# Phase 4 hidden activations: int16 quantisation, DMA transpose and group scales spread through DRAM in place of TensorE transposes

A Trainium2 kernel in Tile, reviewed for correctness before it was run.

## The reference

~~~python
import numpy as np
import jax
import jax.numpy as jnp
def _softmax(x, axis=-1):
    return jax.nn.softmax(x, axis=axis)
def _gelu(x):
    return jax.nn.gelu(x, approximate=True)
def _silu(x):
    return jax.nn.silu(x)
def _sigmoid(x):
    return jax.nn.sigmoid(x)
def _layernorm(x, axis=-1, eps=1e-05):
    m = jnp.mean(x, axis=axis, keepdims=True)
    v = jnp.var(x, axis=axis, keepdims=True)
    return (x - m) / jnp.sqrt(v + eps)
def _scatter_add(tgt, idx, src, axis=0):
    return tgt.at[idx].add(src)
def _segment_sum(src, seg, n):
    return jax.ops.segment_sum(src, seg, n)
kernel_name = 'mk_flamingo_gated_d2_seqx_r4_423b48'
def setup_inputs(seed: int=0):
    np.random.seed(seed)
    _w = jnp.asarray
    def _rec_inputs():
        import jax
        import jax.numpy as jnp
        _rk = jax.random.key(seed)
        x = 0.0003765 + 1 * jax.random.normal(jax.random.fold_in(_rk, 1), (8, 256, 512), jnp.float32)
        _lenS = 256 - jax.random.randint(jax.random.fold_in(_rk, 7), (8,), 0, max(1, 256 // 4) + 1, jnp.int32)
        _lenS2 = 256 - jax.random.randint(jax.random.fold_in(_rk, 8), (8,), 0, max(1, 256 // 4) + 1, jnp.int32)
        _ctx_2048P = jax.random.normal(jax.random.fold_in(_rk, 11), (8, 16, 512), jnp.float32)
        _ctx_2048c = jax.random.dirichlet(jax.random.fold_in(_rk, 511), 0.3 * jnp.ones((16,), jnp.float32), (8, 256))
        _ctx_2048t = jnp.einsum('bsk,bkd->bsd', _ctx_2048c, _ctx_2048P)
        _ctx_2048t = _ctx_2048t * jax.lax.rsqrt(jnp.mean(jnp.square(_ctx_2048t)) + 1e-12) * 0.953939
        ctx_2048 = -0.000292821 + 1.00034 * (_ctx_2048t + 0.3 * jax.random.normal(jax.random.fold_in(_rk, 611), (8, 256, 512), jnp.float32))
        _validS = jnp.arange(256)[None, :] < _lenS[:, None]
        _validS2 = jnp.arange(256)[None, :] < _lenS2[:, None]
        _causal = jnp.tril(jnp.ones((256, 256), dtype=bool))
        mask_BxS2_bk0 = jnp.logical_not(jnp.broadcast_to(_validS2[:, :], (8, 256)))
        _g = jax.random.normal(jax.random.fold_in(_rk, 9001), (2, 2), jnp.float32)
        _g = jnp.sign(_g) * jnp.maximum(jnp.abs(_g), 1.0) + (_g == 0) * 1.0
        g_xattn = _g[0]
        g_ffn = _g[1]
        return (x, ctx_2048, mask_BxS2_bk0, g_xattn, g_ffn)
    x, ctx_2048, mask_BxS2_bk0, g_xattn, g_ffn = _rec_inputs()
    def _L0_xattn_setup():
        import jax, jax.numpy as jnp
        import numpy as np
        key = jax.random.key(seed)
        k1, k2, k3, k4, k5 = jax.random.split(key, 5)
        B, D_MODEL, L = (2, 256, 512)
        HEAD_DIM = 8
        H = D_MODEL // HEAD_DIM
        return {'k': jax.random.normal(k1, (B, D_MODEL, L), dtype=jnp.float32), 'v': jax.random.normal(k2, (B, D_MODEL, L), dtype=jnp.float32), 'q': jax.random.normal(k3, (B, D_MODEL, L), dtype=jnp.float32), 'ssm_kernel': jax.random.normal(k4, (H, L), dtype=jnp.float32), 'D': jax.random.normal(k5, (H,), dtype=jnp.float32), 'head_dim': HEAD_DIM}
    _L0_xattn_all = _L0_xattn_setup()
    _L0_xattn_in = {k: v for k, v in _L0_xattn_all.items() if k in ('ssm_kernel', 'D')}
    del _L0_xattn_all
    def _L0_ffn_setup():
        import jax, jax.numpy as jnp
        import numpy as np
        D_MODEL = 512
        HIDDEN = 1408
        BATCH, SEQ = (4, 512)
        def _activation_quant(x):
            scale = 127.0 / jnp.clip(jnp.max(jnp.abs(x), axis=-1, keepdims=True), 1e-05, None)
            xq = jnp.clip(jnp.round(x * scale), -128.0, 127.0) / scale
            return x + jax.lax.stop_gradient(xq - x)
        def _weight_quant(w):
            scale = 1.0 / jnp.clip(jnp.mean(jnp.abs(w)), 1e-05, None)
            wq = jnp.clip(jnp.round(w * scale), -1.0, 1.0) / scale
            return w + jax.lax.stop_gradient(wq - w)
        def _bitlinear(x, w):
            return jnp.einsum('bsi,oi->bso', _activation_quant(x), _weight_quant(w))
        key = jax.random.key(seed)
        kx, k1, k2, k3 = jax.random.split(key, 4)
        x = jax.random.normal(kx, (BATCH, SEQ, D_MODEL), dtype=jnp.float32)
        w1 = jax.random.normal(k1, (HIDDEN, D_MODEL), dtype=jnp.float32) * 0.02
        w2 = jax.random.normal(k2, (HIDDEN, D_MODEL), dtype=jnp.float32) * 0.02
        w3 = jax.random.normal(k3, (D_MODEL, HIDDEN), dtype=jnp.float32) * 0.02
        return {'x': x, 'w1': w1, 'w2': w2, 'w3': w3}
    _L0_ffn_all = _L0_ffn_setup()
    _L0_ffn_in = {k: v for k, v in _L0_ffn_all.items() if k in ('w1', 'w2', 'w3')}
    del _L0_ffn_all
    def _L1_xattn_setup():
        import jax, jax.numpy as jnp
        import numpy as np
        key = jax.random.key(seed)
        k1, k2, k3 = jax.random.split(key, 3)
        B, S, D, M = (8, 512, 512, 128)
        hidden_states = jax.random.normal(k1, (B, S, D), dtype=jnp.float32)
        memory_tokens = jax.random.normal(k2, (B, M, D), dtype=jnp.float32)
        memory_mask = jax.random.randint(k3, (B, M), 0, 2).astype(jnp.bool_)
        return {'hidden_states': hidden_states, 'memory_tokens': memory_tokens, 'memory_mask': memory_mask}
    _L1_xattn_all = _L1_xattn_setup()
    _L1_xattn_in = {k: v for k, v in _L1_xattn_all.items() if k in ()}
    del _L1_xattn_all
    def _L1_ffn_setup():
        import jax, jax.numpy as jnp
        import numpy as np
        D_MODEL = 512
        D_FF = 2048
        GSIZE = 64
        ACT_BITS = 8
        QB = 2 ** (ACT_BITS - 1) - 1
        EPS = 1e-05
        def _ste(x, q):
            return x + jax.lax.stop_gradient(q - x)
        def _quant_weight_1b(w):
            scale = jnp.mean(jnp.abs(w))
            return _ste(w, jnp.sign(w) * scale)
        def _quant_act(x):
            shp = x.shape
            xg = x.reshape(shp[:-1] + (shp[-1] // GSIZE, GSIZE))
            s = jnp.clip(jnp.max(jnp.abs(xg), axis=-1, keepdims=True), EPS, None)
            q = jnp.round(jnp.clip(xg * (QB / s), -QB, QB)) * (s / QB)
            return _ste(x, q.reshape(shp))
        def _bitlinear(x, w):
            return _quant_act(x) @ _quant_weight_1b(w).T
        key = jax.random.key(seed)
        kx, k1, k2, k3 = jax.random.split(key, 4)
        x = jax.random.normal(kx, (4, 512, D_MODEL), dtype=jnp.float32)
        w1 = jax.random.normal(k1, (D_FF, D_MODEL), dtype=jnp.float32) * 0.02
        w2 = jax.random.normal(k2, (D_FF, D_MODEL), dtype=jnp.float32) * 0.02
        w3 = jax.random.normal(k3, (D_MODEL, D_FF), dtype=jnp.float32) * 0.02
        return {'x': x, 'w1': w1, 'w2': w2, 'w3': w3}
    _L1_ffn_all = _L1_ffn_setup()
    _L1_ffn_in = {k: v for k, v in _L1_ffn_all.items() if k in ('w1', 'w2', 'w3')}
    del _L1_ffn_all
    return {'x': x, 'ctx_2048': ctx_2048, 'mask_BxS2_bk0': mask_BxS2_bk0, 'g_xattn': g_xattn, 'g_ffn': g_ffn, 'L0_xattn_ssm_kernel': _L0_xattn_in['ssm_kernel'], 'L0_xattn_D': _L0_xattn_in['D'], 'L0_ffn_w1': _L0_ffn_in['w1'], 'L0_ffn_w2': _L0_ffn_in['w2'], 'L0_ffn_w3': _L0_ffn_in['w3'], 'L1_ffn_w1': _L1_ffn_in['w1'], 'L1_ffn_w2': _L1_ffn_in['w2'], 'L1_ffn_w3': _L1_ffn_in['w3']}
def reference(x, ctx_2048, mask_BxS2_bk0, g_xattn, g_ffn, L0_xattn_ssm_kernel, L0_xattn_D, L0_ffn_w1, L0_ffn_w2, L0_ffn_w3, L1_ffn_w1, L1_ffn_w2, L1_ffn_w3):
    import jax
    import jax.numpy as jnp
    def _L0_xattn_ref(k, v, q, ssm_kernel, D, head_dim):
        import jax, jax.numpy as jnp
        import numpy as np
        B, HD, L = k.shape
        H = HD // head_dim
        fft_size = 2 * L
        k_ = k.reshape(B, H, head_dim, L)
        v_ = v.reshape(B, H, head_dim, L)
        q_ = q.reshape(B, H, head_dim, L)
        kv = jnp.einsum('bhil,bhjl->bijhl', k_, v_)
        kv_f = jnp.fft.rfft(kv, n=fft_size)
        kernel_f = jnp.fft.rfft(ssm_kernel, n=fft_size)
        y = jnp.fft.irfft(kv_f * kernel_f, n=fft_size)[..., :L]
        out = y + kv * D[None, None, None, :, None]
        out = jnp.einsum('bijhl,bhil->bjhl', out, q_)
        out = jnp.transpose(out, (0, 2, 1, 3)).reshape(B, H * head_dim, L)
        return out.astype(k.dtype)
    def _L0_ffn_ref(x, w1, w2, w3):
        import jax, jax.numpy as jnp
        import numpy as np
        D_MODEL = 512
        HIDDEN = 1408
        BATCH, SEQ = (4, 512)
        def _activation_quant(x):
            scale = 127.0 / jnp.clip(jnp.max(jnp.abs(x), axis=-1, keepdims=True), 1e-05, None)
            xq = jnp.clip(jnp.round(x * scale), -128.0, 127.0) / scale
            return x + jax.lax.stop_gradient(xq - x)
        def _weight_quant(w):
            scale = 1.0 / jnp.clip(jnp.mean(jnp.abs(w)), 1e-05, None)
            wq = jnp.clip(jnp.round(w * scale), -1.0, 1.0) / scale
            return w + jax.lax.stop_gradient(wq - w)
        def _bitlinear(x, w):
            return jnp.einsum('bsi,oi->bso', _activation_quant(x), _weight_quant(w))
        h = jax.nn.silu(_bitlinear(x, w1)) * _bitlinear(x, w2)
        return _bitlinear(h, w3)
    def _L1_xattn_ref(hidden_states, memory_tokens, memory_mask):
        import jax, jax.numpy as jnp
        import numpy as np
        B, S, D = hidden_states.shape
        scale = 1.0 / jnp.sqrt(jnp.asarray(D, hidden_states.dtype))
        scores = jnp.einsum('bsd,bmd->bsm', hidden_states, memory_tokens) * scale
        neg_inf = jnp.asarray(-1e+30, scores.dtype)
        scores = jnp.where(memory_mask[:, None, :], scores, neg_inf)
        attn = jax.nn.softmax(scores, axis=-1)
        readout = jnp.einsum('bsm,bmd->bsd', attn, memory_tokens)
        valid_b = jnp.any(memory_mask, axis=-1)
        out = jnp.where(valid_b[:, None, None], readout, jnp.zeros_like(readout))
        return out
    def _L1_ffn_ref(x, w1, w2, w3):
        import jax, jax.numpy as jnp
        import numpy as np
        D_MODEL = 512
        D_FF = 2048
        GSIZE = 64
        ACT_BITS = 8
        QB = 2 ** (ACT_BITS - 1) - 1
        EPS = 1e-05
        def _ste(x, q):
            return x + jax.lax.stop_gradient(q - x)
        def _quant_weight_1b(w):
            scale = jnp.mean(jnp.abs(w))
            return _ste(w, jnp.sign(w) * scale)
        def _quant_act(x):
            shp = x.shape
            xg = x.reshape(shp[:-1] + (shp[-1] // GSIZE, GSIZE))
            s = jnp.clip(jnp.max(jnp.abs(xg), axis=-1, keepdims=True), EPS, None)
            q = jnp.round(jnp.clip(xg * (QB / s), -QB, QB)) * (s / QB)
            return _ste(x, q.reshape(shp))
        def _bitlinear(x, w):
            return _quant_act(x) @ _quant_weight_1b(w).T
        h = jax.nn.silu(_bitlinear(x, w1)) * _bitlinear(x, w2)
        return _bitlinear(h, w3)
    x = x + jnp.tanh(g_xattn[0]) * _L0_xattn_ref(ctx_2048, ctx_2048, _layernorm(x, axis=-1), L0_xattn_ssm_kernel, L0_xattn_D, 8)
    x = x + jnp.tanh(g_ffn[0]) * _L0_ffn_ref(_layernorm(x, axis=-1), L0_ffn_w1, L0_ffn_w2, L0_ffn_w3)
    x = x + jnp.tanh(g_xattn[1]) * _L1_xattn_ref(_layernorm(x, axis=-1), ctx_2048, mask_BxS2_bk0)
    x = x + jnp.tanh(g_ffn[1]) * _L1_ffn_ref(_layernorm(x, axis=-1), L1_ffn_w1, L1_ffn_w2, L1_ffn_w3)
    return x
_drawn_inputs = setup_inputs
def setup_inputs(seed=0):
    import zlib
    import numpy as np
    out = dict(_drawn_inputs(seed))
    spreads = {'g_ffn': (-1.0, 0.6)}
    factors = {'L0_ffn_w1': 8.0,
     'L0_ffn_w2': 8.0,
     'L0_ffn_w3': 8.0,
     'L1_ffn_w1': 8.0,
     'L1_ffn_w2': 8.0,
     'L1_ffn_w3': 8.0}
    for name, (base, spread) in spreads.items():
        noise = np.random.default_rng([zlib.crc32(name.encode()), seed]).standard_normal(out[name].shape)
        drawn = base * np.exp(spread * noise) if base else spread * noise
        out[name] = jnp.asarray(drawn.astype(out[name].dtype))
    for name, factor in factors.items():
        out[name] = (out[name] * factor).astype(out[name].dtype)
    return out
~~~

## The kernel before

This version passed the check below.

~~~python
import math
from contextlib import ExitStack
import concourse.bass as bass
import concourse.tile as tile
from concourse import mybir
from concourse.masks import make_identity
from concourse._compat import with_exitstack
F32 = mybir.dt.float32
BF16 = mybir.dt.bfloat16
F32R = mybir.dt.float32r
I8 = mybir.dt.int8
U8 = mybir.dt.uint8
AF = mybir.ActivationFunctionType
ALU = mybir.AluOpType
AX = mybir.AxisListType
PSUM = bass.MemoryType.PSUM
P = 128
B, S, L = 8, 256, 512
NT = B * S // P
NL = L // P
H, HD = 32, 8
HH = HD // 2
NPAIR = HD * (HD + 1) // 2
ND = HD // 2
HX = 2 * HD
NW = ND - 1
W0 = NW * ND
YB = 64
FF0, FF1 = 1408, 2048
NF0, NF1 = FF0 // P, FF1 // P
GS = 64
LN_EPS = 1e-5
Q_EPS = 1e-5
GRP = 4
MAGIC = 12582912.0
@with_exitstack
def flamingo_gated_kernel(
    ctx: ExitStack,
    tc: tile.TileContext,
    x: bass.AP,
    ctx_heads: bass.AP,
    ctx_t: bass.AP,
    ctx_n: bass.AP,
    mask: bass.AP,
    g_xattn: bass.AP,
    g_ffn: bass.AP,
    ssm_pad: bass.AP,
    ssm_d: bass.AP,
    w0: list,
    w1: list,
    out: bass.AP,
):
    nc = tc.nc
    const = ctx.enter_context(tc.tile_pool(name="const", bufs=1))
    small = ctx.enter_context(tc.tile_pool(name="small", bufs=3))
    ps_tr = ctx.enter_context(tc.tile_pool(name="ps_tr", bufs=2, space=PSUM))
    dram = ctx.enter_context(tc.tile_pool(name="dram", bufs=1, space=bass.MemoryType.DRAM))
    ident = const.tile([P, P], F32, name="ident")
    make_identity(nc, ident)
    ident_h = const.tile([P, P], BF16, name="ident_h")
    nc.vector.tensor_copy(ident_h, ident)
    ones = const.tile([P, P], F32, name="ones")
    nc.gpsimd.memset(ones, 1.0)
    neg_magic = const.tile([P, 1], F32, name="neg_magic")
    nc.gpsimd.memset(neg_magic, -MAGIC)
    ln_eps = const.tile([P, 1], F32, name="ln_eps")
    nc.gpsimd.memset(ln_eps, LN_EPS)
    xs = const.tile([P, NT, L], F32, name="xs")
    for t in range(NT):
        nc.scalar.dma_start(out=xs[:, t, :], in_=x[t * P : (t + 1) * P, :])
    gates_in = const.tile([P, 4], F32, name="gates_in")
    nc.gpsimd.dma_start(out=gates_in[:, 0:2], in_=g_xattn.partition_broadcast(P))
    nc.gpsimd.dma_start(out=gates_in[:, 2:4], in_=g_ffn.partition_broadcast(P))
    gates = const.tile([P, 4], F32, name="gates")
    nc.scalar.activation(gates, gates_in, AF.Tanh)
    gate_x = [gates[:, 0:1], gates[:, 1:2]]
    gate_f = [gates[:, 2:3], gates[:, 3:4]]
    wmean0 = const.tile([P, 3], F32, name="wmean0")
    wscale0 = const.tile([P, 3], F32, name="wscale0")
    wmean1 = const.tile([P, 3], F32, name="wmean1")
    gw0 = const.tile([P, 1], F32, name="gw0")
    gw1 = const.tile([P, 1], F32, name="gw1")
    def ln_stats(pool, ts):
        n = len(ts)
        mv = small.tile([P, GRP, 2], F32, tag="mv", name=f"mv_{pool.name}_{ts[0]}")
        for j, t in enumerate(ts):
            st = small.tile([P, nc.vector.BN_STATS_DIM], F32, tag="st", name="st")
            nc.vector.bn_stats(st, xs[:, t, :])
            nc.vector.bn_aggr(mv[:, j, :], st)
        std = small.tile([P, GRP], F32, tag="std", name="std")
        nc.scalar.activation(std[:, :n], mv[:, :n, 1], AF.Sqrt, bias=ln_eps)
        rstd = small.tile([P, GRP], F32, tag="rstd", name="rstd")
        nc.vector.reciprocal(rstd[:, :n], std[:, :n])
        return mv, rstd
    def ln_apply(o, t, stats, j):
        mv, rstd = stats
        nc.vector.tensor_scalar(
            o, xs[:, t, :], mv[:, j, 0:1], rstd[:, j : j + 1], ALU.subtract, ALU.mult
        )
    def abs_sum(junk_pool, w, width, o):
        n = width // 512
        part = small.tile([P, 16], F32, tag="abs_part", name="abs_part")
        for c in range(n):
            piece = w[:, c * 512 : (c + 1) * 512]
            junk = piece
            if junk_pool is not None:
                junk = junk_pool.tile([P, 512], BF16, tag="abs_junk", name="abs_junk")
            nc.scalar.activation(junk, piece, AF.Abs, accum_out=part[:, c : c + 1])
        nc.vector.reduce_sum(o, part[:, :n], axis=AX.X)
    def all_partitions(o, sums, scale):
        tot = ps_tr.tile([P, 512], F32, tag="tr", name="tot")
        nc.tensor.matmul(tot[:, 0:1], ones, sums, start=True, stop=True)
        nc.vector.tensor_scalar(o, tot[:, 0:1], scale, None, ALU.mult)
    def residual(t, po, factor):
        nc.vector.scalar_tensor_tensor(
            xs[:, t, :], po, factor, xs[:, t, :], op0=ALU.mult, op1=ALU.add
        )
    wpool0 = tc.tile_pool(name="w0", bufs=1)
    with wpool0 as wp0:
        w0q = [
            wp0.tile([P, NL, FF0], BF16, name="w0_1"),
            wp0.tile([P, NL, FF0], BF16, name="w0_2"),
            wp0.tile([P, NF0, L], BF16, name="w0_3"),
        ]
        with ExitStack() as ph:
            big = ph.enter_context(tc.tile_pool(name="p1big", bufs=1))
            p2 = ph.enter_context(tc.tile_pool(name="p1", bufs=2))
            p3 = ph.enter_context(tc.tile_pool(name="p1in", bufs=3))
            ps_y = ph.enter_context(tc.tile_pool(name="ps_y", bufs=3, space=PSUM))
            ssm = big.tile([H, P + L], F32, name="ssm")
            nc.sync.dma_start(out=ssm, in_=ssm_pad)
            skip = big.tile([H, 1], F32, name="skip")
            nc.sync.dma_start(out=skip, in_=ssm_d.rearrange("(h o) -> h o", o=1))
            nc.vector.tensor_add(ssm[:, P : P + 1], ssm[:, P : P + 1], skip)
            ssm_skip = dram.tile([H, P + L], F32, name="ssm_skip")
            nc.sync.dma_start(out=ssm_skip, in_=ssm)
            qT = big.tile([P, NL * B, S], F32, name="qT")
            def view(ap, *dims):
                return bass.AP(ap.tensor, ap.offset, [list(ap.ap[0]), *[list(d) for d in dims]])
            def twice(out, src):
                nc.scalar.copy(
                    out.rearrange("p a (r i) -> p a r i", r=2),
                    src.unsqueeze(2).to_broadcast([P, NL * B, 2, HD]),
                )
            def products(h):
                toep = p3.tile([P, L], F32, tag="toep", name="toep")
                nc.sync.dma_start(
                    out=toep, in_=view_dram(ssm_skip, h * (P + L) + 1, [[1, P], [1, L]])
                )
                ch = p3.tile([P, NL * B, HD], F32, tag="ch", name="ch")
                nc.sync.dma_start(out=ch.rearrange("p a i -> p (a i)"), in_=ctx_heads[h])
                cx = p2.tile([P, NL * B, HX], F32, tag="cx", name="cx")
                twice(cx, ch)
                kv = p2.tile([P, NL * B, NPAIR], F32, tag="kv", name="kv")
                nc.gpsimd.tensor_tensor(
                    kv[:, :, 0 : ND * HD].rearrange("p a (i d) -> p a i d", d=ND),
                    cx[:, :, 0:HD].unsqueeze(3).to_broadcast([P, NL * B, HD, ND]),
                    view(cx, [HX, NL * B], [1, HD], [1, ND]),
                    ALU.mult,
                )
                nc.gpsimd.tensor_tensor(
                    kv[:, :, ND * HD : NPAIR], ch[:, :, 0:ND], ch[:, :, ND:HD], ALU.mult
                )
                return toep, kv
            def view_dram(t, offset, dims):
                return bass.AP(t.tensor, t.offset + offset, dims)
            def head_matmuls(toep, kv):
                ys = []
                for half in range(NL // 2):
                    y = ps_y.tile([P, 2, B, YB], F32, tag="y", name="y")
                    for k in range(2):
                        li = 2 * half + k
                        for mi in range(li + 1):
                            d = li - mi
                            nc.tensor.matmul(
                                y[:, k, :, W0 : W0 + NPAIR],
                                toep[:, d * P : (d + 1) * P],
                                kv[:, mi * B : (mi + 1) * B, :].rearrange("p b n -> p (b n)"),
                                start=(mi == 0),
                                stop=(mi == li),
                            )
                    w = y[:, :, :, HD * ND : HD * ND + W0]
                    nc.scalar.copy(y[:, :, :, 0:W0], w)
                    ys.append(y)
                return ys
            def head_products(h, ys):
                prod = p2.tile([P, NL * B, HD, HD], F32, tag="prod", name="prod")
                qh = qT[:, :, h * HD : (h + 1) * HD]
                qx = p2.tile([P, NL * B, HX], F32, tag="qx", name="qx")
                twice(qx, qh)
                n = 2 * B
                for half, y in enumerate(ys):
                    yv = y.rearrange("p k b n -> p (k b) n")
                    r = slice(half * n, (half + 1) * n)
                    q = qx[:, r, :]
                    nc.vector.tensor_tensor(
                        prod[:, r, :, 0:ND],
                        yv[:, :, W0 : W0 + ND * HD].rearrange("p a (i d) -> p a i d", d=ND),
                        view(q, [HX, n], [1, HD], [1, ND]),
                        ALU.mult,
                    )
                    nc.vector.tensor_tensor(
                        prod[:, r, :, ND].rearrange("p a (r i) -> p a r i", r=2),
                        yv[:, :, W0 + ND * HD : W0 + NPAIR]
                        .unsqueeze(2)
                        .to_broadcast([P, n, 2, ND]),
                        view(q[:, :, ND:HX], [HX, n], [ND, 2], [1, ND]),
                        ALU.mult,
                    )
                    nc.vector.tensor_tensor(
                        prod[:, r, :, ND + 1 : HD],
                        view(yv[:, :, ND - 1 : YB], [YB, n], [ND, HD], [ND - 1, NW]),
                        view(q[:, :, HD - NW : HX], [HX, n], [1, HD], [1, NW]),
                        ALU.mult,
                    )
                nc.vector.tensor_reduce(qh, prod, AX.X, ALU.add)
            def normalised_transposed(g):
                ts = list(range(g * GRP, (g + 1) * GRP))
                stats = ln_stats(p2, ts)
                for j, t in enumerate(ts):
                    xn = p2.tile([P, L], F32, tag="xn", name="xn")
                    ln_apply(xn, t, stats, j)
                    tr = ps_tr.tile([P, NL, P], F32, tag="tr", name="tr")
                    for c in range(NL):
                        nc.tensor.transpose(tr[:, c, :], xn[:, c * P : (c + 1) * P], ident)
                    rows = qT.rearrange("p (c b) s -> p c (b s)", b=B)
                    nc.scalar.copy(rows[:, :, t * P : (t + 1) * P], tr)
            stages = {}
            def load_w0(i):
                st = big.tile([P, NL * FF0], F32, tag="w0st", name=f"w0st_{i}")
                nc.sync.dma_start(
                    out=st.rearrange("p (c f) -> p c f", c=NL if i < 2 else NF0),
                    in_=w0[i].rearrange("(c p) f -> p c f", p=P),
                )
                stages[i] = st
                tot = small.tile([P, 1], F32, tag="wtot", name="wtot")
                abs_sum(p2, st, NL * FF0, tot)
                wm = wmean0[:, i : i + 1]
                all_partitions(wm, tot, 1.0 / (L * FF0))
                nc.vector.tensor_scalar(wm, wm, Q_EPS, None, ALU.max)
                nc.vector.reciprocal(wscale0[:, i : i + 1], wm)
            def quant_w0(i):
                st = stages.pop(i)
                n = NL * FF0
                q = w0q[i].rearrange("p c f -> p (c f)")
                step = n // 4
                for a in range(0, n, step):
                    r = p2.tile([P, step], I8, tag="w0r", name="w0r")
                    nc.scalar.activation(
                        r, st[:, a : a + step], AF.Copy, scale=wscale0[:, i : i + 1]
                    )
                    nc.gpsimd.tensor_scalar(
                        q[:, a : a + step], r, 1.0, -1.0, ALU.min, ALU.max
                    )
            ahead = products(0)
            ys = head_matmuls(*ahead)
            for g in range(NT // GRP):
                normalised_transposed(g)
            for h in range(H):
                nxt = head_matmuls(*products(h + 1)) if h + 1 < H else None
                head_products(h, ys)
                ys = nxt
                if h % 8 == 1 and h // 8 < 3:
                    load_w0(h // 8)
                if h % 8 == 5 and h // 8 < 3:
                    quant_w0(h // 8)
            nc.vector.tensor_mul(gw0, wmean0[:, 2:3], gate_f[0])
            for t in range(NT):
                tr = ps_tr.tile([P, L], F32, tag="tr", name="tr_back")
                rows = qT.rearrange("p (c b) s -> p c (b s)", b=B)
                for c in range(NL):
                    nc.tensor.transpose(
                        tr[:, c * P : (c + 1) * P], rows[:, c, t * P : (t + 1) * P], ident
                    )
                residual(t, tr, gate_x[0])
        ps_mm = ctx.enter_context(tc.tile_pool(name="ps_mm", bufs=4, space=PSUM))
        ps_o = ctx.enter_context(tc.tile_pool(name="ps_o", bufs=2, space=PSUM))
        wp1 = ctx.enter_context(tc.tile_pool(name="w1", bufs=1, side="right"))
        w1q = [
            wp1.tile([P, NL, FF1], F32R, name="w1_1"),
            wp1.tile([P, NL, FF1], F32R, name="w1_2"),
            wp1.tile([P, NF1, L], F32R, name="w1_3"),
        ]
        with ExitStack() as ph:
            p2 = ph.enter_context(tc.tile_pool(name="p2", bufs=2))
            w1sum = small.tile([P, 3, 2 * NL], F32, tag="w1sum", name="w1sum")
            def prep_w1(k):
                i, c = k // (2 * NL), k % (2 * NL)
                half = FF1 // 2
                st = p2.tile([P, half], F32, tag="w1st", name="w1st")
                w = w1[i].rearrange("(c p) f -> p c f", p=P)
                if i < 2:
                    cols = slice((c % 2) * half, (c % 2 + 1) * half)
                    nc.sync.dma_start(out=st, in_=w[:, c // 2, cols])
                    dst = w1q[i][:, c // 2, cols]
                else:
                    nc.sync.dma_start(
                        out=st.rearrange("p (c f) -> p c f", c=2), in_=w[:, 2 * c : 2 * c + 2, :]
                    )
                    dst = w1q[i][:, 2 * c : 2 * c + 2, :].rearrange("p c f -> p (c f)")
                nc.scalar.activation(dst, st, AF.Sign)
                abs_sum(None, st, half, w1sum[:, i, c : c + 1])
                if c == 2 * NL - 1:
                    tot = small.tile([P, 1], F32, tag="wtot", name="wtot1")
                    nc.vector.reduce_sum(tot, w1sum[:, i, :], axis=AX.X)
                    all_partitions(wmean1[:, i : i + 1], tot, 1.0 / (L * FF1))
                    if i == 2:
                        nc.vector.tensor_mul(gw1, wmean1[:, 2:3], gate_f[1])
            def row_quant(src, dst, tag):
                am = small.tile([P, 1], F32, tag="am" + tag, name="am")
                nc.vector.tensor_reduce(am, src, AX.X, ALU.max, apply_absolute_value=True)
                nc.vector.tensor_scalar(am, am, Q_EPS, None, ALU.max)
                sc = small.tile([P, 1], F32, tag="sc" + tag, name="sc")
                nc.vector.reciprocal(sc, am)
                nc.vector.tensor_scalar(sc, sc, 127.0, None, ALU.mult)
                inv = small.tile([P, 1], F32, tag="inv" + tag, name="inv")
                nc.vector.tensor_scalar(inv, am, 1.0 / 127.0, None, ALU.mult)
                nc.vector.tensor_scalar(src, src, sc, MAGIC, ALU.mult, ALU.add)
                nc.scalar.activation(dst, src, AF.Identity, bias=neg_magic)
                return inv
            def transposed(dst, src, n, copy):
                for c0 in range(0, n, 8):
                    m = min(8, n - c0)
                    tr = ps_tr.tile([P, 8, P], BF16, tag="tr", name="trh")
                    for c in range(m):
                        nc.tensor.transpose(
                            tr[:, c, :], src[:, (c0 + c) * P : (c0 + c + 1) * P], ident_h
                        )
                    copy(dst[:, c0 : c0 + m, :], tr[:, :m, :])
            st2 = {}
            def front(t):
                j = t % GRP
                if j == 0:
                    st2["s"] = ln_stats(p2, list(range(t, t + GRP)))
                xn = p2.tile([P, L], F32, tag="xn", name="xn2")
                ln_apply(xn, t, st2["s"], j)
                xq = p2.tile([P, L], BF16, tag="xq", name="xq")
                inv = row_quant(xn, xq, "x")
                f1 = small.tile([P, 2], F32, tag="f1", name="f1")
                nc.gpsimd.tensor_scalar(f1, wmean0[:, 0:2], inv, None, ALU.mult)
                xqT = p2.tile([P, NL, P], BF16, tag="xqT", name="xqT")
                transposed(xqT, xq, NL, nc.vector.tensor_copy)
                return xqT, f1
            def up(t, xqT, f1):
                hh = p2.tile([P, FF0], F32, tag="hh", name="hh")
                for f0 in range(0, FF0, 512):
                    fw = min(512, FF0 - f0)
                    pa = ps_mm.tile([P, 512], F32, tag="mm", name="pa")
                    pb = ps_mm.tile([P, 512], F32, tag="mm", name="pb")
                    for i, pp in ((0, pa), (1, pb)):
                        for c in range(NL):
                            nc.tensor.matmul(
                                pp[:, :fw],
                                xqT[:, c, :],
                                w0q[i][:, c, f0 : f0 + fw],
                                start=(c == 0),
                                stop=(c == NL - 1),
                            )
                    sl = p2.tile([P, 512], F32, tag="sl", name="sl")
                    nc.scalar.activation(sl[:, :fw], pa[:, :fw], AF.Silu, scale=f1[:, 0:1])
                    nc.vector.scalar_tensor_tensor(
                        hh[:, f0 : f0 + fw], pb[:, :fw], f1[:, 1:2], sl[:, :fw],
                        op0=ALU.mult, op1=ALU.mult,
                    )
                return hh
            def requant(t, hh):
                hq = p2.tile([P, FF0], BF16, tag="hq", name="hq")
                inv = row_quant(hh, hq, "h")
                f3 = small.tile([P, 1], F32, tag="f3", name="f3")
                nc.gpsimd.tensor_scalar(f3, inv, gw0, None, ALU.mult)
                return hq, f3
            def down(t, hq, f3):
                hqT = p2.tile([P, NF0, P], BF16, tag="hqT", name="hqT")
                transposed(hqT, hq, NF0, nc.scalar.copy)
                po = ps_o.tile([P, L], F32, tag="o", name="po")
                for c in range(NF0):
                    nc.tensor.matmul(
                        po, hqT[:, c, :], w0q[2][:, c, :], start=(c == 0), stop=(c == NF0 - 1)
                    )
                residual(t, po, f3)
            fr = {0: front(0)}
            hhs = {}
            for t in range(NT + 1):
                if t >= 1:
                    hqf = requant(t - 1, hhs.pop(t - 1))
                if t + 1 < NT:
                    fr[t + 1] = front(t + 1)
                if t < NT:
                    hhs[t] = up(t, *fr.pop(t))
                if t >= 1:
                    down(t - 1, *hqf)
                if t < 3 * NL:
                    prep_w1(2 * t)
                    prep_w1(2 * t + 1)
    with ExitStack() as ph:
        p2 = ph.enter_context(tc.tile_pool(name="p3", bufs=2))
        p3 = ph.enter_context(tc.tile_pool(name="p3in", bufs=3))
        scale = 1.0 / math.sqrt(L)
        st3 = {}
        def load_batch(b):
            cT = p3.tile([P, NL, S], F32, tag="cT", name="cT")
            nc.sync.dma_start(out=cT.rearrange("p c m -> p (c m)"), in_=ctx_t[b])
            cN = p3.tile([P, S // P, L], F32, tag="cN", name="cN")
            nc.sync.dma_start(out=cN, in_=ctx_n[b].rearrange("(c p) d -> p c d", p=P))
            mu = p3.tile([P, S], U8, tag="mu", name="mu")
            nc.gpsimd.dma_start(out=mu, in_=mask[b].partition_broadcast(P))
            mf = p2.tile([P, S], F32, tag="mf", name="mf")
            nc.vector.tensor_copy(mf, mu)
            valid = small.tile([P, 1], F32, tag="valid", name="valid")
            nc.vector.tensor_reduce(valid, mf, AX.X, ALU.max)
            gv = small.tile([P, 1], F32, tag="gv", name="gv")
            nc.vector.tensor_mul(gv, valid, gate_x[1])
            neg = p2.tile([P, S], F32, tag="neg", name="neg")
            nc.vector.tensor_scalar(neg, mf, 1.0, 1e30, ALU.subtract, ALU.mult)
            return cT, cN, mf, neg, gv
        def scores(t, batch):
            cT, _, mf, neg, _ = batch
            j = t % GRP
            if j == 0:
                st3["s"] = ln_stats(p2, list(range(t, t + GRP)))
            xn = p2.tile([P, L], F32, tag="xn", name="xn3")
            ln_apply(xn, t, st3["s"], j)
            tr = ps_tr.tile([P, NL, P], F32, tag="tr", name="tr3")
            for c in range(NL):
                nc.tensor.transpose(tr[:, c, :], xn[:, c * P : (c + 1) * P], ident)
            xT = p2.tile([P, NL, P], F32, tag="xT", name="xT")
            nc.scalar.copy(xT, tr)
            ps = ps_mm.tile([P, 512], F32, tag="mm", name="ps")
            for c in range(NL):
                nc.tensor.matmul(
                    ps[:, :S], xT[:, c, :], cT[:, c, :], start=(c == 0), stop=(c == NL - 1)
                )
            s = p2.tile([P, S], F32, tag="s", name="s")
            nc.vector.scalar_tensor_tensor(
                s, ps[:, :S], scale, mf, op0=ALU.mult, op1=ALU.mult
            )
            nc.gpsimd.tensor_tensor(s, s, neg, ALU.add)
            nmx = small.tile([P, 1], F32, tag="nmx", name="nmx")
            nc.vector.tensor_reduce(nmx, s, AX.X, ALU.max, negate=True)
            e = p2.tile([P, S], F32, tag="e", name="e")
            den = small.tile([P, 1], F32, tag="den", name="den")
            nc.scalar.activation(e, s, AF.Exp, bias=nmx, accum_out=den)
            return e, den
        def readout(t, batch, e, den):
            cN, gv = batch[1], batch[4]
            fac = small.tile([P, 1], F32, tag="fac", name="fac")
            nc.vector.reciprocal(fac, den)
            nc.vector.tensor_mul(fac, fac, gv)
            tr = ps_tr.tile([P, S // P, P], F32, tag="tr", name="tre")
            for c in range(S // P):
                nc.tensor.transpose(tr[:, c, :], e[:, c * P : (c + 1) * P], ident)
            eT = p2.tile([P, S // P, P], F32, tag="eT", name="eT")
            nc.scalar.copy(eT, tr)
            po = ps_o.tile([P, L], F32, tag="o", name="po3")
            for c in range(S // P):
                nc.tensor.matmul(
                    po, eT[:, c, :], cN[:, c, :], start=(c == 0), stop=(c == S // P - 1)
                )
            residual(t, po, fac)
        batches = {0: load_batch(0)}
        pend = None
        for t in range(NT):
            b = t // 2
            if t % 2 == 0 and b + 1 < B:
                batches[b + 1] = load_batch(b + 1)
            got = scores(t, batches[b])
            if pend is not None:
                readout(*pend)
            pend = (t, batches[b], *got)
        readout(*pend)
    with ExitStack() as ph:
        p2 = ph.enter_context(tc.tile_pool(name="p4", bufs=2))
        p1 = ph.enter_context(tc.tile_pool(name="p4one", bufs=1))
        NB = FF1 // 512
        st4 = {}
        def group_quant(v, n, tag):
            ng = n // GS
            vg = v.rearrange("p (g k) -> p g k", k=GS)
            am = small.tile([P, ng], F32, tag="gam" + tag, name="gam")
            nc.vector.tensor_reduce(am, vg, AX.X, ALU.max, apply_absolute_value=True)
            nc.vector.tensor_scalar(am, am, Q_EPS, None, ALU.max)
            r = small.tile([P, ng], F32, tag="gr" + tag, name="gr")
            nc.vector.reciprocal(r, am)
            nc.vector.tensor_scalar(r, r, 127.0, None, ALU.mult)
            nc.vector.tensor_scalar(am, am, 1.0 / 127.0, None, ALU.mult)
            q = p2.tile([P, n], I8, tag="q" + tag, name="q")
            qg = q.rearrange("p (g k) -> p g k", k=GS)
            nc.vector.tensor_tensor(
                qg, vg, r.unsqueeze(2).to_broadcast([P, ng, GS]), ALU.mult
            )
            back = am.unsqueeze(2).to_broadcast([P, ng, GS])
            if tag == "x":
                nc.vector.tensor_tensor(vg, qg, back, ALU.mult)
            else:
                nc.scalar.copy(v, q)
                nc.gpsimd.tensor_tensor(vg, vg, back, ALU.mult)
        def split_transposed(pool, v, tag):
            tr = ps_tr.tile([P, NL, P], F32, tag="tr", name="tr4")
            for c in range(NL):
                nc.tensor.transpose(tr[:, c, :], v[:, c * P : (c + 1) * P], ident)
            hi = pool.tile([P, NL, P], F32R, tag="hi" + tag, name="hi")
            nc.scalar.copy(hi, tr)
            lo = pool.tile([P, NL, P], F32R, tag="lo" + tag, name="lo")
            nc.vector.tensor_tensor(lo, tr, hi.bitcast(F32), ALU.subtract)
            return hi, lo
        def front(t):
            j = t % GRP
            if j == 0:
                st4["s"] = ln_stats(p2, list(range(t, t + GRP)))
            xn = p2.tile([P, L], F32, tag="xn", name="xn4")
            ln_apply(xn, t, st4["s"], j)
            group_quant(xn, L, "x")
            return xn
        def up_block(xT, hh, f):
            f0 = f * 512
            pa = ps_mm.tile([P, 512], F32, tag="mm", name="pa4")
            pb = ps_mm.tile([P, 512], F32, tag="mm", name="pb4")
            for i, pp in ((0, pa), (1, pb)):
                for c in range(NL):
                    for k in range(2):
                        nc.tensor.matmul(
                            pp,
                            xT[k][:, c, :],
                            w1q[i][:, c, f0 : f0 + 512],
                            start=(c == 0 and k == 0),
                            stop=(c == NL - 1 and k == 1),
                        )
            sl = p2.tile([P, 512], F32, tag="sl", name="sl4")
            nc.scalar.activation(sl, pa, AF.Silu, scale=wmean1[:, 0:1])
            nc.vector.scalar_tensor_tensor(
                hh[:, f0 : f0 + 512], pb, wmean1[:, 1:2], sl, op0=ALU.mult, op1=ALU.mult
            )
        def down(t, hT):
            po = ps_o.tile([P, L], F32, tag="o", name="po4")
            for b in range(NB):
                for c in range(NL):
                    for k in range(2):
                        nc.tensor.matmul(
                            po,
                            hT[b][k][:, c, :],
                            w1q[2][:, b * NL + c, :],
                            start=(b == 0 and c == 0 and k == 0),
                            stop=(b == NB - 1 and c == NL - 1 and k == 1),
                        )
            residual(t, po, gw1)
            nc.sync.dma_start(out=out[t * P : (t + 1) * P, :], in_=xs[:, t, :])
        xT = split_transposed(p2, front(0), "x")
        prev = None
        for t in range(NT + 1):
            hT = []
            nxt = None
            hh = p2.tile([P, FF1], F32, tag="hh", name="hh4") if t < NT else None
            for f in range(NB):
                if t < NT:
                    up_block(xT, hh, f)
                    if f % 2 == 1:
                        group_quant(hh[:, (f - 1) * 512 : (f + 1) * 512], 1024, "h")
                if prev is not None:
                    hT.append(split_transposed(p1, prev[:, f * 512 : (f + 1) * 512], f"h{f}"))
                if f == 1 and t + 1 < NT:
                    nxt = front(t + 1)
            if nxt is not None:
                xT = split_transposed(p2, nxt, "x")
            if prev is not None:
                down(t - 1, hT)
            prev = hh
def kernel(**inputs):
    import numpy as np
    import concourse.bacc as bacc
    from concourse.bass_utils import run_bass_kernel_spmd
    a = {k: np.asarray(v) for k, v in inputs.items()}
    cx = a["ctx_2048"]
    heads = cx.reshape(B, H, HD, NL, P)[..., ::-1].transpose(1, 4, 3, 0, 2)
    ctx_t = cx.reshape(B, S, NL, P).transpose(0, 3, 2, 1)
    ssm = a["L0_xattn_ssm_kernel"]
    arrays = {
        "x": a["x"].reshape(B * S, L),
        "ctx_heads": heads.reshape(H, P, NL * B * HD),
        "ctx_t": ctx_t.reshape(B, P, NL * S),
        "ctx_n": cx,
        "mask": a["mask_BxS2_bk0"],
        "g_xattn": a["g_xattn"],
        "g_ffn": a["g_ffn"],
        "ssm_pad": np.concatenate([np.zeros((H, P), ssm.dtype), ssm], axis=1),
        "ssm_d": a["L0_xattn_D"],
    }
    for layer in ("L0", "L1"):
        for w in ("w1", "w2", "w3"):
            arrays[f"{layer}_{w}t"] = a[f"{layer}_ffn_{w}"].T
    arrays = {f"in_{k}": np.ascontiguousarray(v) for k, v in arrays.items()}
    nc = bacc.Bacc("TRN2", target_bir_lowering=False, num_devices=1)
    aps = {
        k: nc.dram_tensor(k, v.shape, mybir.dt.from_np(v.dtype), kind="ExternalInput").ap()
        for k, v in arrays.items()
    }
    names = list(aps)
    out = nc.dram_tensor("out", (B * S, L), F32, kind="ExternalOutput").ap()
    with tile.TileContext(nc) as tc:
        flamingo_gated_kernel(
            tc,
            *[aps[k] for k in names[:9]],
            [aps[k] for k in names[9:12]],
            [aps[k] for k in names[12:15]],
            out,
        )
    r = run_bass_kernel_spmd(nc, [arrays], core_ids=[0])
    return r.results[0]["out"].reshape(B, S, L)
~~~

## The change

The last feed-forward phase used to quantise the hidden row, scale it back, and transpose the fp32 result on TensorE through PSUM. This version quantises each 1024-column half to int16 and transposes the integers with one DMA. The per-group scales are transposed once on TensorE and broadcast to the transposed layout through a small DRAM tile. The product of the two, split into high and low F32R parts, feeds the same down projection, which relieves TensorE and the PSUM transpose slots.

~~~diff
--- before.py
+++ after.py
@@ -8,8 +8,9 @@
 F32 = mybir.dt.float32
 BF16 = mybir.dt.bfloat16
 F32R = mybir.dt.float32r
 I8 = mybir.dt.int8
+I16 = mybir.dt.int16
 U8 = mybir.dt.uint8
 AF = mybir.ActivationFunctionType
 ALU = mybir.AluOpType
 AX = mybir.AxisListType
@@ -54,8 +55,9 @@
     const = ctx.enter_context(tc.tile_pool(name="const", bufs=1))
     small = ctx.enter_context(tc.tile_pool(name="small", bufs=3))
     ps_tr = ctx.enter_context(tc.tile_pool(name="ps_tr", bufs=2, space=PSUM))
     dram = ctx.enter_context(tc.tile_pool(name="dram", bufs=1, space=bass.MemoryType.DRAM))
+    p_dram = ctx.enter_context(tc.tile_pool(name="dram4", bufs=3, space=bass.MemoryType.DRAM))
     ident = const.tile([P, P], F32, name="ident")
     make_identity(nc, ident)
     ident_h = const.tile([P, P], BF16, name="ident_h")
     nc.vector.tensor_copy(ident_h, ident)
@@ -469,49 +471,76 @@
             pend = (t, batches[b], *got)
         readout(*pend)
     with ExitStack() as ph:
         p2 = ph.enter_context(tc.tile_pool(name="p4", bufs=2))
+        p3 = ph.enter_context(tc.tile_pool(name="p4three", bufs=3))
         p1 = ph.enter_context(tc.tile_pool(name="p4one", bufs=1))
         NB = FF1 // 512
+        HW = FF1 // 2
+        HC, HG = HW // P, HW // GS
         st4 = {}
-        def group_quant(v, n, tag):
+        def scales(v, n, tag):
             ng = n // GS
-            vg = v.rearrange("p (g k) -> p g k", k=GS)
-            am = small.tile([P, ng], F32, tag="gam" + tag, name="gam")
-            nc.vector.tensor_reduce(am, vg, AX.X, ALU.max, apply_absolute_value=True)
-            nc.vector.tensor_scalar(am, am, Q_EPS, None, ALU.max)
+            back = small.tile([P, ng], F32, tag="gam" + tag, name="gam")
+            nc.vector.tensor_reduce(
+                back, v.rearrange("p (g k) -> p g k", k=GS), AX.X, ALU.max,
+                apply_absolute_value=True,
+            )
+            nc.vector.tensor_scalar(back, back, Q_EPS, 1.0 / 127.0, ALU.max, ALU.mult)
             r = small.tile([P, ng], F32, tag="gr" + tag, name="gr")
-            nc.vector.reciprocal(r, am)
-            nc.vector.tensor_scalar(r, r, 127.0, None, ALU.mult)
-            nc.vector.tensor_scalar(am, am, 1.0 / 127.0, None, ALU.mult)
-            q = p2.tile([P, n], I8, tag="q" + tag, name="q")
-            qg = q.rearrange("p (g k) -> p g k", k=GS)
+            nc.vector.reciprocal(r, back)
+            return back, r
+        def times(out, v, per_group):
+            ng = per_group.shape[-1]
             nc.vector.tensor_tensor(
-                qg, vg, r.unsqueeze(2).to_broadcast([P, ng, GS]), ALU.mult
+                out.rearrange("p (g k) -> p g k", k=GS),
+                v.rearrange("p (g k) -> p g k", k=GS),
+                per_group.unsqueeze(2).to_broadcast([P, ng, GS]),
+                ALU.mult,
             )
-            back = am.unsqueeze(2).to_broadcast([P, ng, GS])
-            if tag == "x":
-                nc.vector.tensor_tensor(vg, qg, back, ALU.mult)
-            else:
-                nc.scalar.copy(v, q)
-                nc.gpsimd.tensor_tensor(vg, vg, back, ALU.mult)
-        def split_transposed(pool, v, tag):
-            tr = ps_tr.tile([P, NL, P], F32, tag="tr", name="tr4")
-            for c in range(NL):
-                nc.tensor.transpose(tr[:, c, :], v[:, c * P : (c + 1) * P], ident)
-            hi = pool.tile([P, NL, P], F32R, tag="hi" + tag, name="hi")
-            nc.scalar.copy(hi, tr)
-            lo = pool.tile([P, NL, P], F32R, tag="lo" + tag, name="lo")
-            nc.vector.tensor_tensor(lo, tr, hi.bitcast(F32), ALU.subtract)
-            return hi, lo
         def front(t):
             j = t % GRP
             if j == 0:
                 st4["s"] = ln_stats(p2, list(range(t, t + GRP)))
             xn = p2.tile([P, L], F32, tag="xn", name="xn4")
             ln_apply(xn, t, st4["s"], j)
-            group_quant(xn, L, "x")
+            back, r = scales(xn, L, "x")
+            q = p2.tile([P, L], I8, tag="qx", name="qx")
+            times(q, xn, r)
+            times(xn, q, back)
             return xn
+        def split(pool, v, tag):
+            hi = pool.tile([P, NL, P], F32R, tag="hi" + tag, name="hi")
+            nc.scalar.copy(hi, v)
+            lo = pool.tile([P, NL, P], F32R, tag="lo" + tag, name="lo")
+            nc.vector.tensor_tensor(lo, v, hi.bitcast(F32), ALU.subtract)
+            return hi, lo
+        def front_transposed(v):
+            tr = ps_tr.tile([P, NL, P], F32, tag="tr", name="tr4")
+            for c in range(NL):
+                nc.tensor.transpose(tr[:, c, :], v[:, c * P : (c + 1) * P], ident)
+            return split(p2, tr, "x")
+        def half_quantised(hh):
+            back, r = scales(hh, HW, "h")
+            q = p2.tile([P, HW], I16, tag="qh", name="qh")
+            times(q, hh, r)
+            qT = p3.tile([P, HC, P], I16, tag="qT", name="qT4")
+            nc.sync.dma_start_transpose(out=qT, in_=q)
+            return qT, back
+        def scales_spread(back):
+            tr = ps_tr.tile([P, 512], F32, tag="tr", name="trs")
+            nc.tensor.transpose(tr[:HG, :P], back, ident)
+            flat = p2.tile([HG, P], F32, tag="flat", name="flat")
+            nc.scalar.copy(flat, tr[:HG, :P])
+            d = p_dram.tile([HG, P], F32, tag="d", name="d")
+            nc.sync.dma_start(out=d, in_=flat)
+            sT = p3.tile([P, HC, P], F32, tag="sT", name="sT")
+            for half in range(2):
+                nc.sync.dma_start(
+                    out=sT[half * GS : (half + 1) * GS],
+                    in_=bass.AP(d.tensor, d.offset + half * P, [[0, GS], [2 * P, HC], [1, P]]),
+                )
+            return sT
         def up_block(xT, hh, f):
             f0 = f * 512
             pa = ps_mm.tile([P, 512], F32, tag="mm", name="pa4")
             pb = ps_mm.tile([P, 512], F32, tag="mm", name="pb4")
@@ -527,10 +556,16 @@
                         )
             sl = p2.tile([P, 512], F32, tag="sl", name="sl4")
             nc.scalar.activation(sl, pa, AF.Silu, scale=wmean1[:, 0:1])
             nc.vector.scalar_tensor_tensor(
-                hh[:, f0 : f0 + 512], pb, wmean1[:, 1:2], sl, op0=ALU.mult, op1=ALU.mult
+                hh, pb, wmean1[:, 1:2], sl, op0=ALU.mult, op1=ALU.mult
             )
+        def hidden_parts(halves, f):
+            qT, sT = halves[f // 2]
+            c = slice((f % 2) * NL, (f % 2 + 1) * NL)
+            v = p2.tile([P, NL, P], F32, tag="v", name="v4")
+            nc.vector.tensor_tensor(v, qT[:, c, :], sT[:, c, :], ALU.mult)
+            return split(p1, v, f"h{f}")
         def down(t, hT):
             po = ps_o.tile([P, L], F32, tag="o", name="po4")
             for b in range(NB):
                 for c in range(NL):
@@ -543,28 +578,33 @@
                             stop=(b == NB - 1 and c == NL - 1 and k == 1),
                         )
             residual(t, po, gw1)
             nc.sync.dma_start(out=out[t * P : (t + 1) * P, :], in_=xs[:, t, :])
-        xT = split_transposed(p2, front(0), "x")
+        xT = front_transposed(front(0))
         prev = None
         for t in range(NT + 1):
-            hT = []
+            hT, halves = [], []
             nxt = None
-            hh = p2.tile([P, FF1], F32, tag="hh", name="hh4") if t < NT else None
             for f in range(NB):
                 if t < NT:
-                    up_block(xT, hh, f)
+                    if f % 2 == 0:
+                        hh = p2.tile([P, HW], F32, tag="hh", name="hh4")
+                    up_block(xT, hh[:, (f % 2) * 512 : (f % 2 + 1) * 512], f)
+                    if f == 2:
+                        halves[0] = (halves[0][0], scales_spread(halves[0][1]))
                     if f % 2 == 1:
-                        group_quant(hh[:, (f - 1) * 512 : (f + 1) * 512], 1024, "h")
+                        halves.append(half_quantised(hh))
                 if prev is not None:
-                    hT.append(split_transposed(p1, prev[:, f * 512 : (f + 1) * 512], f"h{f}"))
+                    if f == 0:
+                        prev[1] = (prev[1][0], scales_spread(prev[1][1]))
+                    hT.append(hidden_parts(prev, f))
                 if f == 1 and t + 1 < NT:
                     nxt = front(t + 1)
             if nxt is not None:
-                xT = split_transposed(p2, nxt, "x")
+                xT = front_transposed(nxt)
             if prev is not None:
                 down(t - 1, hT)
-            prev = hh
+            prev = halves
 def kernel(**inputs):
     import numpy as np
     import concourse.bacc as bacc
     from concourse.bass_utils import run_bass_kernel_spmd
~~~

## The check

The check is the build for the chip, then a run in the instruction-level simulator with its race detector on. The run must end, and the outputs must be finite and agree with the reference within bounds. The ways it can end:

A. it passes
B. a data race: two accesses to the same memory (SBUF, PSUM or DRAM) that nothing orders, a PSUM bank conflict among them
C. a semaphore race: a wait that different increments can meet, or an increment or clear that is not ordered with a wait and can change what the wait sees
D. deadlock or hang: instructions wait on each other for ever, whether the build finds the cycle, the simulator stops, or the run times out
E. NaN or inf turns up in an output or on the way
F. wrong values: finite, but they differ from the reference by more than the check allows
G. a read of memory that was never written or still holds another tile's data, or an access out of bounds
H. the build refuses the kernel: no space, an operand or instruction that the hardware rules do not allow, or a check of the builder such as low-precision accumulation
I. the chip stops the program with an error

## The review, before the run

**DMA transpose (least trusted).** `nc.sync.dma_start_transpose(out=qT, in_=q)` takes a [128, 1024] int16 SBUF tile to [128, 8, 128].
- It is issued from SP, writes SBUF, has a 2-byte element and 128 partitions, and its tiles are 32-byte aligned. These are the conditions on the Trainium skill's "DMA: Bandwidth & Descriptors" page.
- That page names bf16 and fp16 as the 2-byte types. An int16 operand is the same width, but the builder could refuse it.
- The consumer needs `qT[p, c, s] = q[s, c*128+p]`. This is the natural blocked form for a 3-D output, but no line of the earlier kernel used it.
- All transposes are on one queue, so two streams cannot corrupt each other.

**Scale layout.** Hidden column `c*128+p` belongs to group `2c + p//64`.
- `d` holds [group, row], so the element sits at `(2c+half)*128 + s`.
- The source `d.offset + half * P, [[0, GS], [2 * P, HC], [1, P]]` gives exactly that.
- The largest offset is 128+1792+127 = 2047 of 2048, so it stays inside the tile. Both partition halves of `sT` are written before `v` reads them.

**DRAM ordering.** `d` is written by one DMA and read by two through a raw `bass.AP(d.tensor, ...)`.
- `ssm_skip` already used this construction in DRAM. `view(cx, ...)` used it on a rotating SBUF tile. Tracking by tensor should therefore cover the read after write.

**Slots, in code order.**
- `qT` (3): a at f=1, b at f=3, c at the next trip's f=1. The fourth comes at f=3, after the last use of a at f=1.
- `sT` (3): made at f=2 and at the next trip's f=0. Each is consumed within the two blocks that need it, so at most two are live when a new one is taken.
- `hh` (2, now half width): finished after `times(q, hh, r)`.
- `gamh` (3): half 1's `back` lives from f=3 to the next f=0, with no other allocation between.
- `v`, `flat`, `qh` (2 each) are drained by the copy, DMA or split that follows.
- `hih{f}`/`loh{f}` keep one slot each, freed by the previous `down`, as before.
- Every allocation finds a free slot when the code runs in order, so no slot cycle appears.

**Loop ends.** At t=0 `prev` is None. `halves[0]` exists before f=2 rewrites it. At t=16 only `prev` is consumed, with `prev[1]` expanded at f=0 before f=2 reads it.

**Space.** Per partition, phase 4 holds:
- const about 34.3 KB, `small` about 2.8 KB, w1 98.3 KB;
- `p4` 2×17,408 = 34.8 KB, `p4three` 3×6,144 = 18.4 KB, `p4one` 16.4 KB.

The total is about 205,000 bytes. The "SBUF — State Buffer" page of the Trainium skill gives about 208 KiB (212,992). Phase 2 already fitted with about 212,200, so this fits. PSUM pools are unchanged: 2+4+2 banks.

**PSUM.** `nc.tensor.transpose(tr[:HG, :P], back, ident)` writes [16, 128], and only that region is copied to `flat`. The tile is a normal `tr` slot, so nothing unwritten is read and no bank is shared by two tiles.

**Shapes and dtypes.** `tensor_tensor` with int16 and fp32 inputs mirrors the int8 with fp32 form that passed. `split` takes either PSUM (`tr`) or SBUF (`v`), both [P, NL, P]. The F32R producers are unchanged.

**Numerics.** `back = max(am, eps)/127` and `r = 1/back` match the old scales to fp32 rounding. The product stays near ±127 and converts by the same write rounding as before, so int16 does not overflow. The high and low split of `q*back` is the same arithmetic as before. The `x` path keeps int8 and the TensorE transpose.

**Inputs to DVE.** `qT[:, c, :]` and `sT[:, c, :]` both start at partition 0, so the quadrant rule is met.

What remains open is only whether the DMA transpose accepts int16 with a 3-D output and orders the blocks as assumed.

Chances: A 70%, B 5%, C 1%, D 3%, E 1%, F 6%, G 2%, H 11%, I 1%.
Forecast: A

## The result

The version passed the check. It also gave the right result on a Trainium2 chip.

## Why

The version holds because the new path is consistent in layout, every reuse has a free or earlier-released slot, and the arithmetic is the old one in another order. The check and the chip run both ended with right values.

**Transposed integers.** `half_quantised` writes `q` as [128, 1024] int16 and issues `nc.sync.dma_start_transpose(out=qT, in_=q)` into [128, 8, 128]. The pass shows that the builder accepts int16 here. Right values also show that block `c` of `qT` carries columns `c*128` to `c*128+127`, because `down` pairs each block with `w1q[2][:, b * NL + c, :]`. An interleaved block order would have given finite, wrong sums (not run). All these transposes are issued from SP, so there is no second transposing stream.

**Scales.** Column `c*128+p` of a half lies in group `2c + p//64`. `flat` is [16, 128], and `d` stores it row by row. The two reads use `d.offset + half * P, [[0, GS], [2 * P, HC], [1, P]]`, so partition half `half`, block `c`, row `s` reads element `(2c+half)*128 + s`. The largest index is 128 for the half, plus 7·256 for the block, plus 127 for the row, which is 2047 in a tile of 2048 elements. A step of `P` in place of `2 * P` would stay in bounds and pair blocks with the wrong groups (not run).

**The DRAM hop.** `d` is written by one SP DMA and read by two more through a raw `bass.AP(d.tensor, ...)`. Sharing a queue does not order a read after a write. The order must come from the dependency that Tile records on the tensor. `ssm_skip` was already read through such a raw pattern in the version before. The race detector was on and reported nothing.

**Slots over the trips.** In code order, a trip allocates a `qT` at f=1 and another at f=3.
- The next trip reads the first at f=0 and f=1, and the second at f=2 and f=3.
- The next trip's f=1 allocation precedes that trip's last read of the first tile, so in code order it takes a third slot, and `p3` has three.
- The allocation at f=3 follows the last read of the first tile, so its slot is free by then in code order.
- With two slots the f=1 transpose would have waited for a product issued later in the code. No cycle follows from that alone, and it was not run.

`sT` is made at f=2 for the first half and at the next trip's f=0 for the second. Each is read only in two blocks, so three slots are ample. The one-slot `hih{f}` and `loh{f}` tiles are rewritten only after the previous `down` in code order.

**Shorter life of `hh`.** It is now [128, 1024] with two slots and ends at `times(q, hh, r)`. What crosses to the next trip is `prev = halves`. The second half crosses with its raw `back` and is expanded by `prev[1] = (prev[1][0], scales_spread(prev[1][1]))` at f=0, before f=2 reads it. Without that line `sT[:, c, :]` would index a [128, 16] tile with three indices.

**Numbers.** `back` is `max(am, Q_EPS)/127` and `r` is its reciprocal, so values reach about ±127 and fit int16 easily. The integer is multiplied by the fp32 scale and then split into `hi` and `lo`, as before.

**Space.** Phase 4 comes to about 205,000 bytes per partition by count, and the build accepted it.

The evidence does not settle how much slack the slot counts have, nor whether the change is faster. No timing and no run with a part left out is shown.

## On a chip

Two transposing DMA streams in flight at once can silently corrupt both destinations according to the Trainium skill's "DMA: Bandwidth & Descriptors" page. By the code, every DMA transpose here is issued from SP, so that case does not arise. The chip run, which gave the right result, is the evidence for the rest.

## The review in hindsight

The forecast was right. The deciding steps were the two layout counts: the consumer's need for `qT[p, c, s] = q[s, c*128+p]`, and the scale offset "(2c+half)*128 + s", checked against the group of each column and against the end of the tile. The trip-by-trip count of `qT` closed the slot question: in code order the third slot is taken at f=1, and the fourth allocation falls after the last read of the first tile.

The review left int16 and the block order of the transpose open and kept chances on H and F for them. That was fair, since nothing in the earlier kernel decided either.

One bound was loose. For `sT` the review says "at most two are live when a new one is taken". Counted in code order, only one is still to be read at that moment: the first half's at f=0, or the second half's at f=2. The bound still holds, so it changed nothing.

## What to carry to other kernels

When data and its per-group scales reach a matmul by two different transposes, write out the index of one general element on both paths and check that they meet at the same column and row. When a raw access pattern reads a DRAM tile that a DMA has just filled, look for the tracked dependency, since the queue alone does not order the two. When a tile's life moves across a loop trip, count allocations and last reads in code order, and note which allocation precedes the last read of an older tile.
